# A change to a kernel

A Trainium2 kernel in Tile for eight cores. Each change is traced through the code before it is run; then its result is given, and at the end why.

## The inputs

From the reference program:

~~~python
kernel_name = 'mk_audio_tower_d1_tok_aud1d512_r4_1fe26c'
~~~

The reference program's inputs, by name, type and shape, before any split over the cores:

~~~text
x: bfloat16 [64, 5000]
L0_tok_weight: bfloat16 [16, 5000, 128]
L0_tok_bias: bfloat16 [16, 128]
L0_tok_mask: bfloat16 [5000, 128]
L0_attn_gamma: bfloat16 [128]
L0_attn_w_qkv: bfloat16 [128, 1536]
L0_attn_b_qkv: bfloat16 [1536]
L0_attn_w_a: bfloat16 [128, 512]
L0_attn_b_a: bfloat16 [512]
L0_attn_w_out: bfloat16 [512, 128]
L0_attn_b_out: bfloat16 [128]
L0_ffn_Ws: bfloat16 [128, 8]
L0_ffn_bs: bfloat16 [8]
L0_ffn_W1: bfloat16 [8, 128, 512]
L0_ffn_b1: bfloat16 [8, 512]
L0_ffn_W2: bfloat16 [8, 512, 128]
L0_ffn_b2: bfloat16 [8, 128]
~~~

## The kernel

This version passes the check below.

~~~python
import concourse.bass as bass
import concourse.tile as tile
from concourse import mybir
from concourse.masks import make_identity
BF = mybir.dt.bfloat16
F32 = mybir.dt.float32
U32 = mybir.dt.uint32
ALU = mybir.AluOpType
ACTF = mybir.ActivationFunctionType
PSUM = bass.MemoryType.PSUM
ALL = [list(range(8))]
G8 = ("core_a", "core_b", "hbm")
CH = 5
NQ = 125
QA = 112
E = 16
B = 64
T = 128
GROUPS = (3, 3, 3, 3, 2, 1, 1)
def input_shard_spec():
    return {
        "x": (None, G8),
        "L0_tok_weight": (None, G8, None),
        "L0_tok_mask": (G8, None),
    }
def after(tc, dma, inst, why):
    tc.add_manual_dep(dma.ins, inst.ins.name,
                      mybir.DependencyInfo(mybir.DependencyClass.Sync, mybir.DependencyReason.DATA), reason=why)
def kernel(tc, ins, outs):
    nc = tc.nc
    x, W, mask = ins["x"], ins["L0_tok_weight"], ins["L0_tok_mask"]
    out = outs[0]
    W1, W2 = ins["L0_ffn_W1"], ins["L0_ffn_W2"]
    flat = "p a b -> p (a b)"
    with tc.sbuf_pool(name="sb", bufs=1) as sb, tc.tile_pool(name="ps", bufs=1, space=PSUM) as ps:
        xs = sb.tile([B, NQ * CH], BF, name="xs")
        nc.sync.dma_start(out=xs[:], in_=x[:, :])
        mk = sb.tile([128, CH * 128], BF, name="mk")
        mview = mask[:, :].rearrange("(q c) p -> q (c p)", c=CH)
        nc.sync.dma_start(out=mk[:QA], in_=mview[:QA])
        nc.scalar.dma_start(out=mk[QA:NQ], in_=mview[QA:])
        wv = W[:, :, :].rearrange("e (q c) p -> q e (c p)", c=CH)
        wt = sb.tile([128, E, CH * 128], BF, name="wt")
        nc.scalar.dma_start(out=wt[QA:NQ], in_=wv[QA:])
        e0 = 0
        for n in GROUPS:
            nc.sync.dma_start(out=wt[:QA, e0:e0 + n], in_=wv[:QA, e0:e0 + n])
            e0 += n
        wa = sb.tile([128, 512], BF, name="wa")
        nc.sync.dma_start(out=wa[:], in_=ins["L0_attn_w_a"][:, :])
        wqkv = sb.tile([128, 1536], BF, name="wqkv")
        nc.sync.dma_start(out=wqkv[:], in_=ins["L0_attn_w_qkv"][:, :])
        rows = sb.tile([1, 1536 + 512 + 128 + 8 + 128], BF, name="rows")
        off = {}
        o = 0
        for nm, n in (("L0_attn_b_qkv", 1536), ("L0_attn_b_a", 512), ("L0_attn_b_out", 128),
                      ("L0_ffn_bs", 8), ("L0_attn_gamma", 128)):
            nc.gpsimd.dma_start(out=rows[:, o:o + n], in_=ins[nm][:].unsqueeze(0))
            off[nm] = o
            o += n
        def row(nm, a, n):
            return rows[:, off[nm] + a:off[nm] + a + n]
        tb = sb.tile([E, 128], BF, name="tb")
        nc.gpsimd.dma_start(out=tb[:], in_=ins["L0_tok_bias"][:, :])
        wsr = sb.tile([128, 8], BF, name="wsr")
        nc.gpsimd.dma_start(out=wsr[:], in_=ins["L0_ffn_Ws"][:, :])
        b1 = sb.tile([8, 512], BF, name="b1")
        nc.gpsimd.dma_start(out=b1[:], in_=ins["L0_ffn_b1"][:, :])
        b2 = sb.tile([8, 128], BF, name="b2")
        nc.gpsimd.dma_start(out=b2[:], in_=ins["L0_ffn_b2"][:, :])
        ident = sb.tile([128, 128], BF, name="ident")
        make_identity(nc, ident[:])
        warm = sb.tile([128, 1], F32, name="warm")
        one1 = sb.tile([128, 1], F32, name="one1")
        nc.vector.memset(one1[:], 1.0)
        nc.scalar.activation(out=warm[:], in_=one1[:], func=ACTF.Sqrt)
        cm = sb.tile([128, 4, 16], BF, name="cm")
        nc.gpsimd.memset(cm[:], 1.0)
        for g in range(2):
            v = cm[g * 64:(g + 1) * 64]
            nc.gpsimd.affine_select(out=v, in_=v, compare_op=ALU.is_ge, fill=0.0, base=0,
                                    pattern=[[16, 4], [1, 16]], channel_multiplier=-1)
            nc.gpsimd.affine_select(out=v, in_=v, compare_op=ALU.is_ge, fill=0.0, base=0,
                                    pattern=[[-16, 4], [0, 16]], channel_multiplier=1)
        ones = sb.tile([1, 128], BF, name="ones")
        nc.gpsimd.memset(ones[:], 1.0)
        sel = sb.tile([E, 8, E], BF, name="sel")
        nc.gpsimd.tensor_copy(out=sel[:], in_=ident[:E, :E].unsqueeze(1).to_broadcast([E, 8, E]))
        d0 = sb.tile([128, 16, 16], F32, name="d0")
        nc.gpsimd.memset(d0[:], 1.0)
        nc.gpsimd.memset(d0[:, :, 0:1], 0.0)
        epsb = sb.tile([128, 1], F32, name="epsb")
        nc.gpsimd.memset(epsb[:], 1e-5)
        cen = sb.tile([128, 128], BF, name="cen")
        nc.gpsimd.tensor_scalar(out=cen[:], in0=ident[:], scalar1=-1.0 / 128.0, scalar2=None, op0=ALU.add)
        io8 = sb.tile([128, 8], F32, name="io8")
        nc.gpsimd.iota(io8[:], pattern=[[1, 8]], base=0, channel_multiplier=0,
                       allow_small_or_imprecise_dtypes=True)
        dia = sb.tile([128, 8, 128], BF, name="dia")
        nc.gpsimd.memset(dia[:], -1.0)
        for e in range(8):
            nc.gpsimd.affine_select(out=dia[:, e], in_=dia[:, e], compare_op=ALU.not_equal, fill=float(e), base=0,
                                    pattern=[[-1, 128]], channel_multiplier=1)
        onesq = sb.tile([128, 128], BF, name="onesq")
        nc.gpsimd.memset(onesq[:], 1.0)
        xtp = ps.tile([128, CH, B], BF, name="xtp", tag="b0")
        xv = xs[:].rearrange("b (q c) -> b c q", c=CH)
        for c in range(CH):
            nc.tensor.transpose(xtp[:NQ, c], xv[:, c], ident[:B, :B])
        xt = sb.tile([128, CH, B], BF, name="xt")
        nc.vector.tensor_copy(out=xt[:NQ], in_=xtp[:NQ])
        hp = [ps.tile([128, 8, B], F32, name=f"hp{i}", tag=f"b{1 + i}") for i in range(2)]
        e0 = 0
        for gi, n in enumerate(GROUPS):
            wm = sb.tile([128, n, CH * 128], BF, name=f"wm{gi}")
            nc.vector.tensor_tensor(out=wm[:NQ], in0=wt[:NQ, e0:e0 + n],
                                    in1=mk[:NQ].unsqueeze(1).to_broadcast([NQ, n, CH * 128]), op=ALU.mult)
            for k in range(n):
                e = e0 + k
                for c in range(CH):
                    nc.tensor.matmul(hp[e // 8][:, e % 8], wm[:NQ, k, c * 128:(c + 1) * 128], xt[:NQ, c],
                                     start=(e % 8 == 0 and c == 0), stop=(e % 8 == 7 and c == CH - 1),
                                     skip_group_check=True)
            e0 += n
        mine = sb.tile([128, B, E], BF, name="mine")
        recv = sb.tile([128, 8 * T], BF, name="recv")
        nc.scalar.copy(out=mine[:, :, 0:8].rearrange("p b e -> p e b"), in_=hp[0][:])
        nc.scalar.copy(out=mine[:, :B // 2, 8:].rearrange("p b e -> p e b"), in_=hp[1][:, :, :B // 2])
        nc.vector.tensor_copy(out=mine[:, B // 2:, 8:].rearrange("p b e -> p e b"), in_=hp[1][:, :, B // 2:])
        with tc.collective(replica_groups=ALL, shared_outs=[recv[:]], sems=1) as cc:
            (rs,) = cc.sems
            inc = cc.remote_dma_broadcast_einops(recv[:], mine[:].rearrange("p b e -> p (b e)"), remote_sem=rs,
                                                 rearrange="R p (S t) -> S p (R t)")
            cc.wait_inc(rs, inc, acquire=[recv[:]])
        qp = ps.tile([128, 4, 128], F32, name="qp", tag="b3")
        kp = ps.tile([128, 4, 128], F32, name="kp", tag="b4")
        ap_ = ps.tile([128, 4, 128], F32, name="ap_", tag="b5")
        vp = ps.tile([128, 512], F32, name="vp", tag="b6")
        for pt, nm, base in ((ap_, "L0_attn_b_a", 0), (kp, "L0_attn_b_qkv", 512), (qp, "L0_attn_b_qkv", 0)):
            for c in range(4):
                nc.tensor.matmul(pt[:, c], row(nm, base + c * 128, 128), ones[:], start=(c == 0), stop=False,
                                 skip_group_check=True)
        nc.tensor.matmul(vp[:], ones[:], row("L0_attn_b_qkv", 1024, 512), start=True, stop=False)
        gp = ps.tile([128, 32], F32, name="gp", tag="b0")
        nc.tensor.matmul(gp[:, 0:1], row("L0_attn_gamma", 0, 128), ones[:, :1], start=True, stop=False,
                         skip_group_check=True)
        nc.tensor.matmul(gp[:, 8:16], ones[:], row("L0_ffn_bs", 0, 8), start=False, stop=False, skip_group_check=True)
        nc.tensor.matmul(gp[:, 16:24], cen[:], wsr[:], start=False, stop=True, skip_group_check=True)
        gam = sb.tile([128, 1], F32, name="gam")
        nc.vector.tensor_copy(out=gam[:], in_=gp[:, 0:1])
        bsb = sb.tile([128, 8], F32, name="bsb")
        nc.vector.tensor_copy(out=bsb[:], in_=gp[:, 8:16])
        wsc = sb.tile([128, 8], BF, name="wsc")
        nc.vector.tensor_copy(out=wsc[:], in_=gp[:, 16:24])
        h = ps.tile([128, 128], F32, name="h", tag="b7")
        nc.tensor.matmul(h[:], sel[:].rearrange("k a b -> k (a b)"), tb[:], start=True, stop=False)
        for r in range(8):
            nc.tensor.matmul(h[:], recv[:, r * T:(r + 1) * T], ident[:], start=False, stop=(r == 7))
        st = sb.tile([128, 6], F32, name="st")
        mv = sb.tile([128, 2], F32, name="mv")
        bn1 = nc.vector.bn_stats(out=st[:], in_=h[:])
        nc.vector.bn_aggr(out=mv[:], in_=st[:])
        cv = sb.tile([128, 1], F32, name="cv")
        nc.vector.tensor_scalar(out=cv[:], in0=mv[:, 1:2], scalar1=1e-5 * 1e-24 / 128.0, scalar2=None, op0=ALU.max)
        sd = sb.tile([128, 1], F32, name="sd")
        nc.scalar.activation(out=sd[:], in_=cv[:], func=ACTF.Sqrt)
        sc = sb.tile([128, 1], F32, name="sc")
        nc.vector.reciprocal(out=sc[:], in_=sd[:])
        warm2 = sb.tile([128, 1], F32, name="warm2")
        nc.scalar.activation(out=warm2[:], in_=sd[:], func=ACTF.Ln)
        xh = sb.tile([128, 128], BF, name="xh")
        nc.vector.tensor_scalar(out=xh[:], in0=h[:], scalar1=mv[:, 0:1], scalar2=sc[:],
                                op0=ALU.subtract, op1=ALU.mult)
        xhp = ps.tile([128, 128], BF, name="xhp", tag="b0")
        nc.tensor.transpose(xhp[:], xh[:], ident[:])
        xT = sb.tile([128, 128], BF, name="xT")
        nc.vector.tensor_scalar(out=xT[:], in0=xhp[:], scalar1=gam[:], scalar2=None, op0=ALU.mult)
        wo = sb.tile([128, 4, 128], BF, name="wo")
        after(tc, nc.sync.dma_start(out=wo[:], in_=ins["L0_attn_w_out"][:, :].rearrange("(c p) d -> p c d", p=128)),
              bn1, "behind the exchange")
        w1 = sb.tile([128, 8, 512], BF, name="w1")
        w2 = sb.tile([128, 8, 4, 128], BF, name="w2")
        w1v = W1[:, :, :].rearrange("e d f -> d e f")
        w2v = W2[:, :, :].rearrange("e (p c) d -> p e c d", c=4)
        for i in range(2):
            after(tc, nc.sync.dma_start(out=w1[:, i * 4:(i + 1) * 4], in_=w1v[:, i * 4:(i + 1) * 4]),
                  bn1, "behind the exchange")
        for i in range(2):
            after(tc, nc.sync.dma_start(out=w2[:, i * 4:(i + 1) * 4], in_=w2v[:, i * 4:(i + 1) * 4]),
                  bn1, "behind the exchange")
        for c in range(4):
            nc.tensor.matmul(ap_[:, c], wa[:, c * 128:(c + 1) * 128], xT[:], start=False, stop=(c == 3),
                             skip_group_check=True)
        for c in range(4):
            nc.tensor.matmul(kp[:, c], wqkv[:, 512 + c * 128:512 + (c + 1) * 128], xT[:], start=False, stop=(c == 3),
                             skip_group_check=True)
        for c in range(4):
            nc.tensor.matmul(qp[:, c], wqkv[:, c * 128:(c + 1) * 128], xT[:], start=False, stop=(c == 3),
                             skip_group_check=True)
        nc.tensor.matmul(vp[:], xT[:], wqkv[:, 1024:1536], start=False, stop=True)
        nc.tensor.matmul(h[:], ones[:], row("L0_attn_b_out", 0, 128), start=False, stop=False, skip_group_check=True)
        u = sb.tile([128, 4, 128], F32, name="u")
        uc = sb.tile([128, 4, 128], F32, name="uc")
        la = sb.tile([128, 4, 128], F32, name="la")
        L = sb.tile([128, 4, 128], F32, name="L")
        ac = sb.tile([128, 4, 128], F32, name="ac")
        ai = sb.tile([128, 4, 128], F32, name="ai")
        qs = sb.tile([128, 4, 128], BF, name="qs")
        ks = sb.tile([128, 4, 128], BF, name="ks")
        vs = sb.tile([128, 512], BF, name="vs")
        HALF = [slice(0, 2), slice(2, 4)]
        for s in HALF:
            nc.scalar.activation(out=u[:, s], in_=ap_[:, s], func=ACTF.Exp, scale=-1.0)
            nc.vector.tensor_scalar(out=uc[:, s], in0=u[:, s], scalar1=1e10 - 1.0, scalar2=None, op0=ALU.min)
            nc.scalar.activation(out=la[:, s], in_=uc[:, s], func=ACTF.Ln, bias=1.0)
            nc.vector.tensor_tensor_scan(out=L[:, s].rearrange(flat), data0=d0[:].rearrange(flat),
                                         data1=la[:, s].rearrange(flat), initial=0.0, op0=ALU.mult, op1=ALU.add)
        nc.scalar.copy(out=vs[:], in_=vp[:])
        for s in HALF:
            nc.scalar.activation(out=ac[:, s], in_=L[:, s], func=ACTF.Exp, scale=-1.0)
            nc.scalar.activation(out=ai[:, s], in_=L[:, s], func=ACTF.Exp)
            nc.vector.scalar_tensor_tensor(out=qs[:, s], in0=qp[:, s], scalar=0.125, in1=ac[:, s],
                                           op0=ALU.mult, op1=ALU.mult)
            nc.vector.scalar_tensor_tensor(out=ks[:, s], in0=ai[:, s], scalar=1e8, in1=kp[:, s],
                                           op0=ALU.min, op1=ALU.mult)
        cmv = cm[:].rearrange(flat).unsqueeze(1).to_broadcast([128, 4, 64])
        at = []
        for par in range(2):
            s = ps.tile([128, 4, 64], F32, name=f"s{par}", tag=f"b{1 + par}")
            lo = par * 64
            for c in range(4):
                for g in range(2):
                    tk = slice(g * 64, (g + 1) * 64)
                    nc.tensor.matmul(s[tk, c], ks[lo:lo + 64, c, tk], qs[lo:lo + 64, c, tk], start=True, stop=True)
            a = sb.tile([128, 4, 64], BF, name=f"at{par}")
            nc.vector.tensor_tensor(out=a[:], in0=s[:], in1=cmv, op=ALU.mult)
            at.append(a)
        os_ = sb.tile([128, 4, 128], BF, name="os_")
        for g in range(2):
            tk = slice(g * 64, (g + 1) * 64)
            op_ = ps.tile([128, 4, 64], F32, name=f"op{g}", tag=f"b{3 + g}")
            for c in range(4):
                for par in range(2):
                    hd = 2 * c + par
                    nc.tensor.matmul(op_[par * 64:(par + 1) * 64, c], vs[tk, hd * 64:(hd + 1) * 64], at[par][tk, c],
                                     start=True, stop=True)
            if g == 0:
                nc.scalar.copy(out=os_[:, :, tk], in_=op_[:])
            else:
                nc.vector.tensor_copy(out=os_[:, :, tk], in_=op_[:])
        for c in range(4):
            nc.tensor.matmul(h[:], os_[:, c], wo[:, c], start=False, stop=(c == 3), skip_group_check=True)
        hb = sb.tile([128, 128], BF, name="hb")
        nc.scalar.copy(out=hb[:], in_=h[:])
        st2 = sb.tile([128, 6], F32, name="st2")
        mv2 = sb.tile([128, 2], F32, name="mv2")
        nc.vector.bn_stats(out=st2[:], in_=h[:])
        nc.vector.bn_aggr(out=mv2[:], in_=st2[:])
        ln2 = sb.tile([128, 1], F32, name="ln2")
        nc.scalar.activation(out=ln2[:], in_=mv2[:, 1:2], func=ACTF.Ln, bias=epsb[:])
        rs2 = sb.tile([128, 1], F32, name="rs2")
        nc.scalar.activation(out=rs2[:], in_=ln2[:], func=ACTF.Exp, scale=-0.5)
        warm3 = sb.tile([128, 1], F32, name="warm3")
        nc.scalar.activation(out=warm3[:], in_=rs2[:], func=ACTF.Gelu)
        hTp = ps.tile([128, 128], BF, name="hTp", tag="b0")
        nc.tensor.transpose(hTp[:], hb[:], ident[:])
        hT = sb.tile([128, 128], BF, name="hT")
        nc.vector.tensor_copy(out=hT[:], in_=hTp[:])
        rl = ps.tile([128, 8], F32, name="rl", tag="b5")
        nc.tensor.matmul(rl[:], hT[:], wsc[:], start=True, stop=True)
        lgs = sb.tile([128, 8], F32, name="lgs")
        nc.vector.scalar_tensor_tensor(out=lgs[:], in0=rl[:], scalar=rs2[:], in1=bsb[:], op0=ALU.mult, op1=ALU.add)
        m8 = sb.tile([128, 8], F32, name="m8")
        nc.vector.max(out=m8[:], in_=lgs[:])
        i8 = sb.tile([128, 8], U32, name="i8")
        nc.vector.max_index(out=i8[:], in_max=m8[:], in_values=lgs[:])
        idf = sb.tile([128, 1], F32, name="idf")
        nc.vector.tensor_copy(out=idf[:], in_=i8[:, 0:1])
        x2 = sb.tile([128, 128], BF, name="x2")
        nc.vector.tensor_scalar(out=x2[:], in0=h[:], scalar1=mv2[:, 0:1], scalar2=rs2[:],
                                op0=ALU.subtract, op1=ALU.mult)
        D = sb.tile([128, 8, 128], BF, name="D")
        nc.vector.tensor_scalar(out=D[:], in0=dia[:], scalar1=idf[:], scalar2=None, op0=ALU.is_equal)
        ohb = sb.tile([128, 8], BF, name="ohb")
        nc.vector.tensor_scalar(out=ohb[:], in0=io8[:], scalar1=idf[:], scalar2=None, op0=ALU.is_equal)
        xm = sb.tile([128, 8, 128], BF, name="xm")
        for i in range(2):
            xmp = ps.tile([128, 512], F32, name=f"xmp{i}", tag=f"b{1 + i}")
            nc.tensor.matmul(xmp[:], x2[:], D[:, i * 4:(i + 1) * 4].rearrange(flat), start=True, stop=True)
            if i == 0:
                nc.vector.tensor_copy(out=xm[:, i * 4:(i + 1) * 4].rearrange(flat), in_=xmp[:])
            else:
                nc.scalar.copy(out=xm[:, i * 4:(i + 1) * 4].rearrange(flat), in_=xmp[:])
        ohp = ps.tile([8, 128], BF, name="ohp", tag="b0")
        nc.tensor.transpose(ohp[:], ohb[:], ident[:])
        ohT = sb.tile([8, 128], BF, name="ohT")
        nc.vector.tensor_copy(out=ohT[:], in_=ohp[:])
        obc = sb.tile([128, 8, 128], BF, name="obc")
        for i in range(2):
            obp = ps.tile([128, 512], F32, name=f"obp{i}", tag=f"b{3 + i}")
            nc.tensor.matmul(obp[:], onesq[:], D[:, i * 4:(i + 1) * 4].rearrange(flat), start=True, stop=True)
            if i == 0:
                nc.vector.tensor_copy(out=obc[:, i * 4:(i + 1) * 4].rearrange(flat), in_=obp[:])
            else:
                nc.scalar.copy(out=obc[:, i * 4:(i + 1) * 4].rearrange(flat), in_=obp[:])
        y = ps.tile([128, 128], F32, name="y", tag="b1")
        gts = []
        for c in range(4):
            zp = ps.tile([128, 128], F32, name=f"zp{c}", tag=f"b{5 + c % 2}")
            for e in range(8):
                nc.tensor.matmul(zp[:], w1[:, e, bass.ds(c, 128, step=4)], xm[:, e], start=(e == 0), stop=False)
            nc.tensor.matmul(zp[:], b1[:, bass.ds(c, 128, step=4)], ohT[:], start=False, stop=True)
            gt_ = sb.tile([128, 128], BF, name=f"g{c}")
            nc.scalar.activation(out=gt_[:], in_=zp[:], func=ACTF.Gelu)
            gm = sb.tile([128, 8, 128], BF, name=f"gm{c}")
            nc.vector.tensor_tensor(out=gm[:], in0=obc[:], in1=gt_[:].unsqueeze(1).to_broadcast([128, 8, 128]), op=ALU.mult)
            gts.append(gm)
        nc.tensor.matmul(y[:], ohT[:], b2[:], start=True, stop=False)
        for c in range(4):
            for e in range(8):
                nc.tensor.matmul(y[:], gts[c][:, e], w2[:, e, c], start=False, stop=(c == 3 and e == 7))
        sh = sb.tile([128, 8], F32, name="sh")
        nc.vector.tensor_scalar(out=sh[:], in0=lgs[:], scalar1=m8[:, 0:1], scalar2=None, op0=ALU.subtract)
        th = sb.tile([128, 8], F32, name="th")
        nc.scalar.activation(out=th[:], in_=sh[:], func=ACTF.Tanh, scale=0.5)
        den = sb.tile([128, 8], F32, name="den")
        nc.vector.tensor_scalar(out=den[:], in0=th[:], scalar1=-1.0, scalar2=1.0, op0=ALU.mult, op1=ALU.add)
        rden = sb.tile([128, 8], F32, name="rden")
        nc.vector.reciprocal(out=rden[:], in_=den[:])
        ex = sb.tile([128, 8], F32, name="ex")
        nc.vector.scalar_tensor_tensor(out=ex[:], in0=th[:], scalar=1.0, in1=rden[:], op0=ALU.add, op1=ALU.mult)
        ssum = sb.tile([128, 1], F32, name="ssum")
        nc.vector.tensor_reduce(out=ssum[:], in_=ex[:], axis=mybir.AxisListType.X, op=ALU.add)
        pm = sb.tile([128, 1], F32, name="pm")
        nc.vector.reciprocal(out=pm[:], in_=ssum[:])
        h2s = sb.tile([128, 128], F32, name="h2s")
        nc.scalar.copy(out=h2s[:], in_=h[:])
        fin = sb.tile([128, 128], BF, name="fin")
        nc.vector.scalar_tensor_tensor(out=fin[:], in0=y[:], scalar=pm[:], in1=h2s[:], op0=ALU.mult, op1=ALU.add)
        allr = sb.tile([128, 8 * 128], BF, name="allr")
        with tc.collective(replica_groups=ALL, shared_outs=[allr[:]], sems=1) as cc:
            (rs,) = cc.sems
            inc = cc.remote_dma_broadcast_einops(allr[:], fin[:], remote_sem=rs,
                                                 repeat="R (a b) p -> S (R a) (b p)", sizes={"b": 8})
            cc.wait_inc(rs, inc, acquire=[allr[:]])
        nc.sync.dma_start(out=out[:, :, :].rearrange("b e p -> (b e p)").rearrange("(q f) -> q f", q=128), in_=allr[:])
~~~

## The check

Each version is built for the chip and then run in the instruction-level simulator with its race detector on. The run must end, and the outputs must be finite and agree with the reference within bounds. A version can fail by a data race, a semaphore race, a deadlock, NaN or inf, wrong values, a read of memory that it has not written, or a refusal by the build. The simulator fills memory that was never written with NaN and refuses most reads of bytes that still belong to an earlier tile. Tile gives a tile its slot at its first write; tiles of one tag take their slots in the order in which the code first writes them, while other ready work may be reordered; a deadlock over slots is found when the kernel is built.

## Change 1, to the kernel above

~~~diff
--- before.py
+++ after.py
@@ -16,7 +16,8 @@
 E = 16
 B = 64
 T = 128
-GROUPS = (3, 3, 3, 3, 2, 1, 1)
+GROUPS = (1, 3, 3, 3, 3, 1, 1, 1)
+BANKS = ((0, 8), (8, 14), (14, 16))
 def input_shard_spec():
     return {
         "x": (None, G8),
@@ -33,14 +34,15 @@
     W1, W2 = ins["L0_ffn_W1"], ins["L0_ffn_W2"]
     flat = "p a b -> p (a b)"
     with tc.sbuf_pool(name="sb", bufs=1) as sb, tc.tile_pool(name="ps", bufs=1, space=PSUM) as ps:
+        nc.scalar.preload_act_table_set("natural_log_exp_and_others")
+        wv = W[:, :, :].rearrange("e (q c) p -> q e (c p)", c=CH)
+        mview = mask[:, :].rearrange("(q c) p -> q (c p)", c=CH)
+        wt = sb.tile([128, E, CH * 128], BF, name="wt")
+        mk = sb.tile([128, CH * 128], BF, name="mk")
         xs = sb.tile([B, NQ * CH], BF, name="xs")
-        nc.sync.dma_start(out=xs[:], in_=x[:, :])
-        mk = sb.tile([128, CH * 128], BF, name="mk")
-        mview = mask[:, :].rearrange("(q c) p -> q (c p)", c=CH)
+        nc.scalar.dma_start(out=xs[:], in_=x[:, :])
         nc.sync.dma_start(out=mk[:QA], in_=mview[:QA])
         nc.scalar.dma_start(out=mk[QA:NQ], in_=mview[QA:])
-        wv = W[:, :, :].rearrange("e (q c) p -> q e (c p)", c=CH)
-        wt = sb.tile([128, E, CH * 128], BF, name="wt")
         nc.scalar.dma_start(out=wt[QA:NQ], in_=wv[QA:])
         e0 = 0
         for n in GROUPS:
@@ -50,49 +52,48 @@
         nc.sync.dma_start(out=wa[:], in_=ins["L0_attn_w_a"][:, :])
         wqkv = sb.tile([128, 1536], BF, name="wqkv")
         nc.sync.dma_start(out=wqkv[:], in_=ins["L0_attn_w_qkv"][:, :])
+        tb = sb.tile([E, 128], BF, name="tb")
+        nc.scalar.dma_start(out=tb[:], in_=ins["L0_tok_bias"][:, :])
         rows = sb.tile([1, 1536 + 512 + 128 + 8 + 128], BF, name="rows")
         off = {}
         o = 0
         for nm, n in (("L0_attn_b_qkv", 1536), ("L0_attn_b_a", 512), ("L0_attn_b_out", 128),
                       ("L0_ffn_bs", 8), ("L0_attn_gamma", 128)):
-            nc.gpsimd.dma_start(out=rows[:, o:o + n], in_=ins[nm][:].unsqueeze(0))
+            nc.scalar.dma_start(out=rows[:, o:o + n], in_=ins[nm][:].unsqueeze(0))
             off[nm] = o
             o += n
         def row(nm, a, n):
             return rows[:, off[nm] + a:off[nm] + a + n]
-        tb = sb.tile([E, 128], BF, name="tb")
-        nc.gpsimd.dma_start(out=tb[:], in_=ins["L0_tok_bias"][:, :])
         wsr = sb.tile([128, 8], BF, name="wsr")
-        nc.gpsimd.dma_start(out=wsr[:], in_=ins["L0_ffn_Ws"][:, :])
+        nc.scalar.dma_start(out=wsr[:], in_=ins["L0_ffn_Ws"][:, :])
         b1 = sb.tile([8, 512], BF, name="b1")
-        nc.gpsimd.dma_start(out=b1[:], in_=ins["L0_ffn_b1"][:, :])
+        nc.scalar.dma_start(out=b1[:], in_=ins["L0_ffn_b1"][:, :])
         b2 = sb.tile([8, 128], BF, name="b2")
-        nc.gpsimd.dma_start(out=b2[:], in_=ins["L0_ffn_b2"][:, :])
+        nc.scalar.dma_start(out=b2[:], in_=ins["L0_ffn_b2"][:, :])
         ident = sb.tile([128, 128], BF, name="ident")
         make_identity(nc, ident[:])
-        warm = sb.tile([128, 1], F32, name="warm")
-        one1 = sb.tile([128, 1], F32, name="one1")
-        nc.vector.memset(one1[:], 1.0)
-        nc.scalar.activation(out=warm[:], in_=one1[:], func=ACTF.Sqrt)
-        cm = sb.tile([128, 4, 16], BF, name="cm")
-        nc.gpsimd.memset(cm[:], 1.0)
-        for g in range(2):
-            v = cm[g * 64:(g + 1) * 64]
-            nc.gpsimd.affine_select(out=v, in_=v, compare_op=ALU.is_ge, fill=0.0, base=0,
-                                    pattern=[[16, 4], [1, 16]], channel_multiplier=-1)
-            nc.gpsimd.affine_select(out=v, in_=v, compare_op=ALU.is_ge, fill=0.0, base=0,
-                                    pattern=[[-16, 4], [0, 16]], channel_multiplier=1)
         ones = sb.tile([1, 128], BF, name="ones")
         nc.gpsimd.memset(ones[:], 1.0)
         sel = sb.tile([E, 8, E], BF, name="sel")
         nc.gpsimd.tensor_copy(out=sel[:], in_=ident[:E, :E].unsqueeze(1).to_broadcast([E, 8, E]))
-        d0 = sb.tile([128, 16, 16], F32, name="d0")
-        nc.gpsimd.memset(d0[:], 1.0)
-        nc.gpsimd.memset(d0[:, :, 0:1], 0.0)
+        cen = sb.tile([128, 128], BF, name="cen")
+        nc.gpsimd.tensor_scalar(out=cen[:], in0=ident[:], scalar1=-1.0 / 128.0, scalar2=None, op0=ALU.add)
+        avg = sb.tile([128, 128], BF, name="avg")
+        nc.gpsimd.memset(avg[:], 1.0 / 128.0)
+        tiny = sb.tile([128, 1], F32, name="tiny")
+        nc.gpsimd.memset(tiny[:], 1e-36)
         epsb = sb.tile([128, 1], F32, name="epsb")
         nc.gpsimd.memset(epsb[:], 1e-5)
-        cen = sb.tile([128, 128], BF, name="cen")
-        nc.gpsimd.tensor_scalar(out=cen[:], in0=ident[:], scalar1=-1.0 / 128.0, scalar2=None, op0=ALU.add)
+        tri = sb.tile([128, 8, 16], BF, name="tri")
+        nc.gpsimd.memset(tri[:], 1.0)
+        nc.gpsimd.affine_select(out=tri[:], in_=tri[:], compare_op=ALU.is_ge, fill=0.0, base=0,
+                                pattern=[[16, 8], [1, 16]], channel_multiplier=-1)
+        nc.gpsimd.affine_select(out=tri[:], in_=tri[:], compare_op=ALU.is_ge, fill=0.0, base=0,
+                                pattern=[[-16, 8], [0, 16]], channel_multiplier=1)
+        cm = sb.tile([128, 64], BF, name="cm")
+        trif = tri[:].rearrange(flat)
+        for g in range(2):
+            nc.gpsimd.tensor_copy(out=cm[g * 64:(g + 1) * 64], in_=trif[g * 64:(g + 1) * 64, g * 64:(g + 1) * 64])
         io8 = sb.tile([128, 8], F32, name="io8")
         nc.gpsimd.iota(io8[:], pattern=[[1, 8]], base=0, channel_multiplier=0,
                        allow_small_or_imprecise_dtypes=True)
@@ -101,96 +102,100 @@
         for e in range(8):
             nc.gpsimd.affine_select(out=dia[:, e], in_=dia[:, e], compare_op=ALU.not_equal, fill=float(e), base=0,
                                     pattern=[[-1, 128]], channel_multiplier=1)
-        onesq = sb.tile([128, 128], BF, name="onesq")
-        nc.gpsimd.memset(onesq[:], 1.0)
         xtp = ps.tile([128, CH, B], BF, name="xtp", tag="b0")
         xv = xs[:].rearrange("b (q c) -> b c q", c=CH)
         for c in range(CH):
             nc.tensor.transpose(xtp[:NQ, c], xv[:, c], ident[:B, :B])
         xt = sb.tile([128, CH, B], BF, name="xt")
         nc.vector.tensor_copy(out=xt[:NQ], in_=xtp[:NQ])
-        hp = [ps.tile([128, 8, B], F32, name=f"hp{i}", tag=f"b{1 + i}") for i in range(2)]
+        hp = [ps.tile([128, b - a, B], F32, name=f"hp{i}", tag=t)
+              for i, ((a, b), t) in enumerate(zip(BANKS, ("b1", "b2", "b3")))]
+        mine = sb.tile([128, B, E], BF, name="mine")
+        recv = sb.tile([128, 8 * T], BF, name="recv")
         e0 = 0
+        bk = 0
         for gi, n in enumerate(GROUPS):
             wm = sb.tile([128, n, CH * 128], BF, name=f"wm{gi}")
-            nc.vector.tensor_tensor(out=wm[:NQ], in0=wt[:NQ, e0:e0 + n],
-                                    in1=mk[:NQ].unsqueeze(1).to_broadcast([NQ, n, CH * 128]), op=ALU.mult)
             for k in range(n):
                 e = e0 + k
+                nc.vector.tensor_tensor(out=wm[:NQ, k], in0=wt[:NQ, e], in1=mk[:NQ], op=ALU.mult)
+                a, b = BANKS[bk]
                 for c in range(CH):
-                    nc.tensor.matmul(hp[e // 8][:, e % 8], wm[:NQ, k, c * 128:(c + 1) * 128], xt[:NQ, c],
-                                     start=(e % 8 == 0 and c == 0), stop=(e % 8 == 7 and c == CH - 1),
+                    nc.tensor.matmul(hp[bk][:, e - a], wm[:NQ, k, c * 128:(c + 1) * 128], xt[:NQ, c],
+                                     start=(e == a and c == 0), stop=(e == b - 1 and c == CH - 1),
                                      skip_group_check=True)
+                if e == b - 1:
+                    dst = mine[:, :, a:b].rearrange("p b e -> p e b")
+                    if bk < 2:
+                        nc.scalar.copy(out=dst, in_=hp[bk][:])
+                    else:
+                        nc.vector.tensor_copy(out=dst, in_=hp[bk][:])
+                    bk += 1
             e0 += n
-        mine = sb.tile([128, B, E], BF, name="mine")
-        recv = sb.tile([128, 8 * T], BF, name="recv")
-        nc.scalar.copy(out=mine[:, :, 0:8].rearrange("p b e -> p e b"), in_=hp[0][:])
-        nc.scalar.copy(out=mine[:, :B // 2, 8:].rearrange("p b e -> p e b"), in_=hp[1][:, :, :B // 2])
-        nc.vector.tensor_copy(out=mine[:, B // 2:, 8:].rearrange("p b e -> p e b"), in_=hp[1][:, :, B // 2:])
         with tc.collective(replica_groups=ALL, shared_outs=[recv[:]], sems=1) as cc:
             (rs,) = cc.sems
             inc = cc.remote_dma_broadcast_einops(recv[:], mine[:].rearrange("p b e -> p (b e)"), remote_sem=rs,
                                                  rearrange="R p (S t) -> S p (R t)")
             cc.wait_inc(rs, inc, acquire=[recv[:]])
-        qp = ps.tile([128, 4, 128], F32, name="qp", tag="b3")
-        kp = ps.tile([128, 4, 128], F32, name="kp", tag="b4")
-        ap_ = ps.tile([128, 4, 128], F32, name="ap_", tag="b5")
-        vp = ps.tile([128, 512], F32, name="vp", tag="b6")
-        for pt, nm, base in ((ap_, "L0_attn_b_a", 0), (kp, "L0_attn_b_qkv", 512), (qp, "L0_attn_b_qkv", 0)):
-            for c in range(4):
-                nc.tensor.matmul(pt[:, c], row(nm, base + c * 128, 128), ones[:], start=(c == 0), stop=False,
-                                 skip_group_check=True)
-        nc.tensor.matmul(vp[:], ones[:], row("L0_attn_b_qkv", 1024, 512), start=True, stop=False)
+        bt = sb.tile([128, 128], BF, name="bt")
+        btp = ps.tile([128, 128], F32, name="btp", tag="b5")
+        nc.tensor.matmul(btp[:], tb[:], sel[:].rearrange("k a b -> k (a b)"), start=True, stop=True)
+        nc.scalar.copy(out=bt[:], in_=btp[:])
         gp = ps.tile([128, 32], F32, name="gp", tag="b0")
         nc.tensor.matmul(gp[:, 0:1], row("L0_attn_gamma", 0, 128), ones[:, :1], start=True, stop=False,
                          skip_group_check=True)
         nc.tensor.matmul(gp[:, 8:16], ones[:], row("L0_ffn_bs", 0, 8), start=False, stop=False, skip_group_check=True)
         nc.tensor.matmul(gp[:, 16:24], cen[:], wsr[:], start=False, stop=True, skip_group_check=True)
-        gam = sb.tile([128, 1], F32, name="gam")
-        nc.vector.tensor_copy(out=gam[:], in_=gp[:, 0:1])
-        bsb = sb.tile([128, 8], F32, name="bsb")
-        nc.vector.tensor_copy(out=bsb[:], in_=gp[:, 8:16])
-        wsc = sb.tile([128, 8], BF, name="wsc")
-        nc.vector.tensor_copy(out=wsc[:], in_=gp[:, 16:24])
-        h = ps.tile([128, 128], F32, name="h", tag="b7")
-        nc.tensor.matmul(h[:], sel[:].rearrange("k a b -> k (a b)"), tb[:], start=True, stop=False)
-        for r in range(8):
-            nc.tensor.matmul(h[:], recv[:, r * T:(r + 1) * T], ident[:], start=False, stop=(r == 7))
-        st = sb.tile([128, 6], F32, name="st")
-        mv = sb.tile([128, 2], F32, name="mv")
-        bn1 = nc.vector.bn_stats(out=st[:], in_=h[:])
-        nc.vector.bn_aggr(out=mv[:], in_=st[:])
-        cv = sb.tile([128, 1], F32, name="cv")
-        nc.vector.tensor_scalar(out=cv[:], in0=mv[:, 1:2], scalar1=1e-5 * 1e-24 / 128.0, scalar2=None, op0=ALU.max)
-        sd = sb.tile([128, 1], F32, name="sd")
-        nc.scalar.activation(out=sd[:], in_=cv[:], func=ACTF.Sqrt)
-        sc = sb.tile([128, 1], F32, name="sc")
-        nc.vector.reciprocal(out=sc[:], in_=sd[:])
-        warm2 = sb.tile([128, 1], F32, name="warm2")
-        nc.scalar.activation(out=warm2[:], in_=sd[:], func=ACTF.Ln)
-        xh = sb.tile([128, 128], BF, name="xh")
-        nc.vector.tensor_scalar(out=xh[:], in0=h[:], scalar1=mv[:, 0:1], scalar2=sc[:],
-                                op0=ALU.subtract, op1=ALU.mult)
-        xhp = ps.tile([128, 128], BF, name="xhp", tag="b0")
-        nc.tensor.transpose(xhp[:], xh[:], ident[:])
+        gps = sb.tile([128, 24], F32, name="gps")
+        nc.scalar.copy(out=gps[:], in_=gp[:, 0:24])
+        gam = gps[:, 0:1]
+        bsb = gps[:, 8:16]
+        wsc = sb.tile([128, 2, 8], BF, name="wsc")
+        nc.gpsimd.tensor_copy(out=wsc[:, 0], in_=gps[:, 16:24])
+        nc.gpsimd.tensor_tensor(out=wsc[:, 1], in0=gps[:, 16:24], in1=wsc[:, 0], op=ALU.subtract)
+        qp = ps.tile([128, 4, 128], F32, name="qp", tag="b3")
+        kp = ps.tile([128, 4, 128], F32, name="kp", tag="b4")
+        vp = ps.tile([128, 512], F32, name="vp", tag="b6")
+        az = ps.tile([128, 512], F32, name="az", tag="b1")
+        nc.tensor.matmul(vp[:], ones[:], row("L0_attn_b_qkv", 1024, 512), start=True, stop=False)
+        for c in range(4):
+            nc.tensor.matmul(kp[:, c], row("L0_attn_b_qkv", 512 + c * 128, 128), ones[:], start=(c == 0), stop=False,
+                             skip_group_check=True)
+        nc.tensor.matmul(az[:], ones[:], row("L0_attn_b_a", 0, 512), start=True, stop=False)
+        for c in range(4):
+            nc.tensor.matmul(qp[:, c], row("L0_attn_b_qkv", c * 128, 128), ones[:], start=(c == 0), stop=False,
+                             skip_group_check=True)
+        blocks = [bt[:]] + [recv[:, r * T:(r + 1) * T] for r in range(8)]
+        hc = ps.tile([128, 128], F32, name="hc", tag="b5")
+        for i, blk in enumerate(blocks):
+            red = nc.tensor.matmul(hc[:], cen[:], blk, start=(i == 0), stop=(i == 8))
+        sq = sb.tile([128, 128], BF, name="sq")
+        nc.scalar.activation(out=sq[:], in_=hc[:], func=ACTF.Square)
+        gh = sb.tile([128, 128], F32, name="gh")
+        nc.vector.tensor_scalar(out=gh[:], in0=hc[:], scalar1=gam, scalar2=None, op0=ALU.mult)
+        var = ps.tile([128, 128], F32, name="var", tag="b0")
+        nc.tensor.matmul(var[:], avg[:], sq[:], start=True, stop=True)
+        lv = sb.tile([128, 128], F32, name="lv")
+        nc.scalar.activation(out=lv[:], in_=var[:], func=ACTF.Ln, bias=tiny[:])
+        sbc = sb.tile([128, 128], F32, name="sbc")
+        nc.scalar.activation(out=sbc[:], in_=lv[:], func=ACTF.Exp, scale=-0.5)
         xT = sb.tile([128, 128], BF, name="xT")
-        nc.vector.tensor_scalar(out=xT[:], in0=xhp[:], scalar1=gam[:], scalar2=None, op0=ALU.mult)
+        nc.vector.scalar_tensor_tensor(out=xT[:], in0=sbc[:], scalar=(1e-5 * 1e-24 / 128.0) ** -0.5, in1=gh[:],
+                                       op0=ALU.min, op1=ALU.mult)
         wo = sb.tile([128, 4, 128], BF, name="wo")
         after(tc, nc.sync.dma_start(out=wo[:], in_=ins["L0_attn_w_out"][:, :].rearrange("(c p) d -> p c d", p=128)),
-              bn1, "behind the exchange")
+              red, "behind the exchange")
         w1 = sb.tile([128, 8, 512], BF, name="w1")
         w2 = sb.tile([128, 8, 4, 128], BF, name="w2")
         w1v = W1[:, :, :].rearrange("e d f -> d e f")
         w2v = W2[:, :, :].rearrange("e (p c) d -> p e c d", c=4)
         for i in range(2):
             after(tc, nc.sync.dma_start(out=w1[:, i * 4:(i + 1) * 4], in_=w1v[:, i * 4:(i + 1) * 4]),
-                  bn1, "behind the exchange")
+                  red, "behind the exchange")
         for i in range(2):
             after(tc, nc.sync.dma_start(out=w2[:, i * 4:(i + 1) * 4], in_=w2v[:, i * 4:(i + 1) * 4]),
-                  bn1, "behind the exchange")
-        for c in range(4):
-            nc.tensor.matmul(ap_[:, c], wa[:, c * 128:(c + 1) * 128], xT[:], start=False, stop=(c == 3),
-                             skip_group_check=True)
+                  red, "behind the exchange")
+        nc.tensor.matmul(az[:], xT[:], wa[:], start=False, stop=True)
         for c in range(4):
             nc.tensor.matmul(kp[:, c], wqkv[:, 512 + c * 128:512 + (c + 1) * 128], xT[:], start=False, stop=(c == 3),
                              skip_group_check=True)
@@ -198,35 +203,45 @@
             nc.tensor.matmul(qp[:, c], wqkv[:, c * 128:(c + 1) * 128], xT[:], start=False, stop=(c == 3),
                              skip_group_check=True)
         nc.tensor.matmul(vp[:], xT[:], wqkv[:, 1024:1536], start=False, stop=True)
-        nc.tensor.matmul(h[:], ones[:], row("L0_attn_b_out", 0, 128), start=False, stop=False, skip_group_check=True)
-        u = sb.tile([128, 4, 128], F32, name="u")
-        uc = sb.tile([128, 4, 128], F32, name="uc")
-        la = sb.tile([128, 4, 128], F32, name="la")
-        L = sb.tile([128, 4, 128], F32, name="L")
+        h = ps.tile([128, 128], F32, name="h", tag="b7")
+        hT = ps.tile([128, 128], F32, name="hT", tag="b0")
+        for i, blk in enumerate(blocks):
+            nc.tensor.matmul(h[:], blk, ident[:], start=(i == 0), stop=False)
+            nc.tensor.matmul(hT[:], ident[:], blk, start=(i == 0), stop=False)
+        nc.tensor.matmul(h[:], ones[:], row("L0_attn_b_out", 0, 128), start=False, stop=False)
+        nc.tensor.matmul(hT[:], row("L0_attn_b_out", 0, 128), ones[:], start=False, stop=False)
+        u = sb.tile([128, 512], BF, name="u")
+        uc = sb.tile([128, 512], BF, name="uc")
+        la = sb.tile([128, 512], BF, name="la")
+        L = ps.tile([128, 4, 128], F32, name="L", tag="b2")
         ac = sb.tile([128, 4, 128], F32, name="ac")
         ai = sb.tile([128, 4, 128], F32, name="ai")
         qs = sb.tile([128, 4, 128], BF, name="qs")
         ks = sb.tile([128, 4, 128], BF, name="ks")
         vs = sb.tile([128, 512], BF, name="vs")
-        HALF = [slice(0, 2), slice(2, 4)]
-        for s in HALF:
-            nc.scalar.activation(out=u[:, s], in_=ap_[:, s], func=ACTF.Exp, scale=-1.0)
-            nc.vector.tensor_scalar(out=uc[:, s], in0=u[:, s], scalar1=1e10 - 1.0, scalar2=None, op0=ALU.min)
-            nc.scalar.activation(out=la[:, s], in_=uc[:, s], func=ACTF.Ln, bias=1.0)
-            nc.vector.tensor_tensor_scan(out=L[:, s].rearrange(flat), data0=d0[:].rearrange(flat),
-                                         data1=la[:, s].rearrange(flat), initial=0.0, op0=ALU.mult, op1=ALU.add)
-        nc.scalar.copy(out=vs[:], in_=vp[:])
-        for s in HALF:
+        for i in range(2):
+            f = slice(i * 256, (i + 1) * 256)
+            nc.scalar.activation(out=u[:, f], in_=az[:, f], func=ACTF.Exp, scale=-1.0)
+            nc.vector.tensor_scalar(out=uc[:, f], in0=u[:, f], scalar1=1e10 - 1.0, scalar2=None, op0=ALU.min)
+        for i in range(2):
+            f = slice(i * 256, (i + 1) * 256)
+            nc.scalar.activation(out=la[:, f], in_=uc[:, f], func=ACTF.Ln, bias=1.0)
+            for c in (2 * i, 2 * i + 1):
+                nc.tensor.matmul(L[:, c], la[:, c * 128:(c + 1) * 128], trif, start=(c == 0), stop=(c == 3),
+                                 skip_group_check=True)
+        for i in range(2):
+            s = slice(2 * i, 2 * i + 2)
+            nc.scalar.activation(out=ai[:, s], in_=L[:, s], func=ACTF.Exp)
+            nc.vector.scalar_tensor_tensor(out=ks[:, s], in0=ai[:, s], scalar=1e8, in1=kp[:, s],
+                                           op0=ALU.min, op1=ALU.mult)
             nc.scalar.activation(out=ac[:, s], in_=L[:, s], func=ACTF.Exp, scale=-1.0)
-            nc.scalar.activation(out=ai[:, s], in_=L[:, s], func=ACTF.Exp)
             nc.vector.scalar_tensor_tensor(out=qs[:, s], in0=qp[:, s], scalar=0.125, in1=ac[:, s],
                                            op0=ALU.mult, op1=ALU.mult)
-            nc.vector.scalar_tensor_tensor(out=ks[:, s], in0=ai[:, s], scalar=1e8, in1=kp[:, s],
-                                           op0=ALU.min, op1=ALU.mult)
-        cmv = cm[:].rearrange(flat).unsqueeze(1).to_broadcast([128, 4, 64])
+        nc.scalar.copy(out=vs[:], in_=vp[:])
+        cmv = cm[:].unsqueeze(1).to_broadcast([128, 4, 64])
         at = []
         for par in range(2):
-            s = ps.tile([128, 4, 64], F32, name=f"s{par}", tag=f"b{1 + par}")
+            s = ps.tile([128, 4, 64], F32, name=f"s{par}", tag=("b1", "b5")[par])
             lo = par * 64
             for c in range(4):
                 for g in range(2):
@@ -250,75 +265,77 @@
                 nc.vector.tensor_copy(out=os_[:, :, tk], in_=op_[:])
         for c in range(4):
             nc.tensor.matmul(h[:], os_[:, c], wo[:, c], start=False, stop=(c == 3), skip_group_check=True)
-        hb = sb.tile([128, 128], BF, name="hb")
-        nc.scalar.copy(out=hb[:], in_=h[:])
+        for c in range(4):
+            nc.tensor.matmul(hT[:], wo[:, c], os_[:, c], start=False, stop=(c == 3), skip_group_check=True)
         st2 = sb.tile([128, 6], F32, name="st2")
         mv2 = sb.tile([128, 2], F32, name="mv2")
         nc.vector.bn_stats(out=st2[:], in_=h[:])
         nc.vector.bn_aggr(out=mv2[:], in_=st2[:])
         ln2 = sb.tile([128, 1], F32, name="ln2")
+        rs2 = sb.tile([128, 1], F32, name="rs2")
+        hh = sb.tile([128, 128], BF, name="hh")
+        hl = sb.tile([128, 128], BF, name="hl")
+        nc.scalar.copy(out=hh[:], in_=hT[:])
         nc.scalar.activation(out=ln2[:], in_=mv2[:, 1:2], func=ACTF.Ln, bias=epsb[:])
-        rs2 = sb.tile([128, 1], F32, name="rs2")
         nc.scalar.activation(out=rs2[:], in_=ln2[:], func=ACTF.Exp, scale=-0.5)
-        warm3 = sb.tile([128, 1], F32, name="warm3")
-        nc.scalar.activation(out=warm3[:], in_=rs2[:], func=ACTF.Gelu)
-        hTp = ps.tile([128, 128], BF, name="hTp", tag="b0")
-        nc.tensor.transpose(hTp[:], hb[:], ident[:])
-        hT = sb.tile([128, 128], BF, name="hT")
-        nc.vector.tensor_copy(out=hT[:], in_=hTp[:])
+        nc.vector.tensor_tensor(out=hl[:], in0=hT[:], in1=hh[:], op=ALU.subtract)
         rl = ps.tile([128, 8], F32, name="rl", tag="b5")
-        nc.tensor.matmul(rl[:], hT[:], wsc[:], start=True, stop=True)
+        nc.tensor.matmul(rl[:], hh[:], wsc[:, 0], start=True, stop=False)
+        nc.tensor.matmul(rl[:], hh[:], wsc[:, 1], start=False, stop=False)
+        nc.tensor.matmul(rl[:], hl[:], wsc[:, 0], start=False, stop=True)
         lgs = sb.tile([128, 8], F32, name="lgs")
-        nc.vector.scalar_tensor_tensor(out=lgs[:], in0=rl[:], scalar=rs2[:], in1=bsb[:], op0=ALU.mult, op1=ALU.add)
+        nc.vector.scalar_tensor_tensor(out=lgs[:], in0=rl[:], scalar=rs2[:], in1=bsb, op0=ALU.mult, op1=ALU.add)
         m8 = sb.tile([128, 8], F32, name="m8")
         nc.vector.max(out=m8[:], in_=lgs[:])
         i8 = sb.tile([128, 8], U32, name="i8")
         nc.vector.max_index(out=i8[:], in_max=m8[:], in_values=lgs[:])
         idf = sb.tile([128, 1], F32, name="idf")
         nc.vector.tensor_copy(out=idf[:], in_=i8[:, 0:1])
+        nmr = sb.tile([128, 1], F32, name="nmr")
+        nc.gpsimd.tensor_scalar(out=nmr[:], in0=mv2[:, 0:1], scalar1=rs2[:], scalar2=-1.0, op0=ALU.mult, op1=ALU.mult)
         x2 = sb.tile([128, 128], BF, name="x2")
-        nc.vector.tensor_scalar(out=x2[:], in0=h[:], scalar1=mv2[:, 0:1], scalar2=rs2[:],
-                                op0=ALU.subtract, op1=ALU.mult)
+        nc.scalar.activation(out=x2[:], in_=h[:], func=ACTF.Identity, scale=rs2[:], bias=nmr[:])
+        nc.scalar.preload_act_table(ACTF.Gelu)
         D = sb.tile([128, 8, 128], BF, name="D")
-        nc.vector.tensor_scalar(out=D[:], in0=dia[:], scalar1=idf[:], scalar2=None, op0=ALU.is_equal)
+        xm = sb.tile([128, 8, 128], BF, name="xm")
+        for i in range(2):
+            ee = slice(i * 4, (i + 1) * 4)
+            nc.vector.tensor_scalar(out=D[:, ee], in0=dia[:, ee], scalar1=idf[:], scalar2=None, op0=ALU.is_equal)
+            xmp = ps.tile([128, 512], F32, name=f"xmp{i}", tag=f"b{1 + i}")
+            nc.tensor.matmul(xmp[:], x2[:], D[:, ee].rearrange(flat), start=True, stop=True)
+            if i == 0:
+                nc.scalar.copy(out=xm[:, ee].rearrange(flat), in_=xmp[:])
+            else:
+                nc.vector.tensor_copy(out=xm[:, ee].rearrange(flat), in_=xmp[:])
         ohb = sb.tile([128, 8], BF, name="ohb")
-        nc.vector.tensor_scalar(out=ohb[:], in0=io8[:], scalar1=idf[:], scalar2=None, op0=ALU.is_equal)
-        xm = sb.tile([128, 8, 128], BF, name="xm")
-        for i in range(2):
-            xmp = ps.tile([128, 512], F32, name=f"xmp{i}", tag=f"b{1 + i}")
-            nc.tensor.matmul(xmp[:], x2[:], D[:, i * 4:(i + 1) * 4].rearrange(flat), start=True, stop=True)
-            if i == 0:
-                nc.vector.tensor_copy(out=xm[:, i * 4:(i + 1) * 4].rearrange(flat), in_=xmp[:])
-            else:
-                nc.scalar.copy(out=xm[:, i * 4:(i + 1) * 4].rearrange(flat), in_=xmp[:])
+        nc.gpsimd.tensor_scalar(out=ohb[:], in0=io8[:], scalar1=idf[:], scalar2=None, op0=ALU.is_equal)
         ohp = ps.tile([8, 128], BF, name="ohp", tag="b0")
         nc.tensor.transpose(ohp[:], ohb[:], ident[:])
         ohT = sb.tile([8, 128], BF, name="ohT")
         nc.vector.tensor_copy(out=ohT[:], in_=ohp[:])
-        obc = sb.tile([128, 8, 128], BF, name="obc")
-        for i in range(2):
-            obp = ps.tile([128, 512], F32, name=f"obp{i}", tag=f"b{3 + i}")
-            nc.tensor.matmul(obp[:], onesq[:], D[:, i * 4:(i + 1) * 4].rearrange(flat), start=True, stop=True)
-            if i == 0:
-                nc.vector.tensor_copy(out=obc[:, i * 4:(i + 1) * 4].rearrange(flat), in_=obp[:])
-            else:
-                nc.scalar.copy(out=obc[:, i * 4:(i + 1) * 4].rearrange(flat), in_=obp[:])
-        y = ps.tile([128, 128], F32, name="y", tag="b1")
+        zs = [ps.tile([128, 128], F32, name=f"z{c}", tag=f"b{3 + c}") for c in range(4)]
+        for c in range(4):
+            for e in range(4):
+                nc.tensor.matmul(zs[c][:], w1[:, e, bass.ds(c, 128, step=4)], xm[:, e], start=(e == 0), stop=False)
         gts = []
         for c in range(4):
-            zp = ps.tile([128, 128], F32, name=f"zp{c}", tag=f"b{5 + c % 2}")
-            for e in range(8):
-                nc.tensor.matmul(zp[:], w1[:, e, bass.ds(c, 128, step=4)], xm[:, e], start=(e == 0), stop=False)
-            nc.tensor.matmul(zp[:], b1[:, bass.ds(c, 128, step=4)], ohT[:], start=False, stop=True)
+            nc.tensor.matmul(zs[c][:], b1[:, bass.ds(c, 128, step=4)], ohT[:], start=False, stop=False)
+            for e in range(4, 8):
+                nc.tensor.matmul(zs[c][:], w1[:, e, bass.ds(c, 128, step=4)], xm[:, e], start=False, stop=(e == 7))
             gt_ = sb.tile([128, 128], BF, name=f"g{c}")
-            nc.scalar.activation(out=gt_[:], in_=zp[:], func=ACTF.Gelu)
-            gm = sb.tile([128, 8, 128], BF, name=f"gm{c}")
-            nc.vector.tensor_tensor(out=gm[:], in0=obc[:], in1=gt_[:].unsqueeze(1).to_broadcast([128, 8, 128]), op=ALU.mult)
-            gts.append(gm)
+            nc.scalar.activation(out=gt_[:], in_=zs[c][:], func=ACTF.Gelu)
+            gts.append(gt_)
+        y = ps.tile([128, 128], F32, name="y", tag="b0")
         nc.tensor.matmul(y[:], ohT[:], b2[:], start=True, stop=False)
-        for c in range(4):
-            for e in range(8):
-                nc.tensor.matmul(y[:], gts[c][:, e], w2[:, e, c], start=False, stop=(c == 3 and e == 7))
+        ya = [ps.tile([128, 4, 128], F32, name=f"ya{i}", tag=f"b{1 + i}") for i in range(2)]
+        yb = sb.tile([128, 8, 128], BF, name="yb")
+        for i, c in ((0, 0), (0, 1), (0, 2), (1, 0), (1, 1), (1, 2), (0, 3), (1, 3)):
+            nc.tensor.matmul(ya[i][:], gts[c][:], w2[:, i * 4:(i + 1) * 4, c], start=(c == 0), stop=(c == 3))
+        for i in range(2):
+            nc.scalar.copy(out=yb[:, i * 4:i * 4 + 2], in_=ya[i][:, 0:2])
+            nc.vector.tensor_copy(out=yb[:, i * 4 + 2:i * 4 + 4], in_=ya[i][:, 2:4])
+        for e in range(8):
+            nc.tensor.matmul(y[:], D[:, e], yb[:, e], start=False, stop=(e == 7))
         sh = sb.tile([128, 8], F32, name="sh")
         nc.vector.tensor_scalar(out=sh[:], in0=lgs[:], scalar1=m8[:, 0:1], scalar2=None, op0=ALU.subtract)
         th = sb.tile([128, 8], F32, name="th")
~~~

### Trace

1. The diff, hunk by hunk.
 - `GROUPS` becomes eight groups; `BANKS` splits 16 planes 8/6/2.
 - An activation table preload is added; small loads move from gpsimd to scalar queues; `xs` moves to scalar.
 - Constants: `avg`, `tiny`, `tri` and a [128, 64] `cm` arrive; `d0`, `onesq`, `warm`, `one1` leave.
 - Masking becomes one product per plane; `hp` uses tags b1, b2, b3; evacuation moves inside the loop.
 - `bt`/`btp` (b5) are new. `gp` (b0) is evacuated by one copy into `gps`; `gam` and `bsb` become slices of it; `wsc` gains a low half.
 - `az` (b1) replaces `ap_`; `hc` (b5), `var` (b0), `lv`, `sbc` replace the bn_stats norm.
 - `h` (b7) and `hT` (b0) are built later; `L` (b2) becomes a matmul by `trif`.
 - Router: `hh`, `hl`, three matmuls into `rl` (b5). `x2` moves to scalar. `D` is halved, `obc` goes.
 - FFN: `zs` on b3..b6, `ya` on b1/b2, `yb`, then `y` on b0.

2. Group arithmetic. 1+3+3+3+3+1+1+1 = 16. With `BANKS`, e=0 has bk=0, a=0, start at c=0. At e=7, `e == b - 1`, the copy of `hp[0]` issues and bk=1. At e=8, a=8, column 0, start again; e=13 closes bank 1; e=14 opens `hp[2]` and e=15 closes it. Bytes: 8*64*4 = 2048, 6*64*4 = 1536, 2*64*4 = 512. Each is within one 2 KiB bank, and `mine[:, :, a:b]` covers 0..16. After e=15 bk=3 but no trip follows to index it.

3. Does each start flag damage another group? Within `hp[bk]` only the first matmul clears; later planes find clear bits and overwrite, then accumulate over c. The Trainium skill's PSUM page states exactly this per-bank clearing. `h` and `hT` interleave their matmuls but sit on b7 and b0, so neither start clears the other.

4. Tags. b0 runs xtp, gp, var, hT, ohp, y; b1 runs hp0, az, s0, xmp0, ya0; b2 hp1, L, xmp1, ya1; b3 hp2, qp, op0, z0; b4 kp, op1, z1; b5 btp, hc, s1, rl, z2; b6 vp, z3. For b0, `hT` is first written after `lv` reads `var`, and `ohp` after `hl` reads `hT`; the readers precede the successor in code. For b5, `hc` has readers `sq` and `gh`, both before `s1`. No successor's first write is needed by a predecessor's reader, so no cycle over slots shows.

5. The constants. `tri` keeps 16a+b-p >= 0 and p-16a >= 0: source token p is in the same 16-token block and no later than the target. `L[:, c]` = la block transposed times `trif`, giving [feature, token] prefix sums inside 16-token blocks, as the scan with `d0` did. `cm` takes the diagonal 64x64 squares of `trif`, matching the old mask. `la` in BF costs accuracy, but `ac` and `ai` use the same `L`, so most of the error cancels in scores.

6. Who writes the bytes behind `gps`? The read is `nc.scalar.copy(out=gps[:], in_=gp[:, 0:24])`, 24 fp32 columns on 128 partitions, bytes 0..95 of the bank. The writers of `gp` are three matmuls:
 - `gp[:, 0:1]`: column 0, bytes 0..3.
 - `gp[:, 8:16]`: columns 8..15, bytes 32..63.
 - `gp[:, 16:24]`: columns 16..23, bytes 64..95.
 Columns 1..7, bytes 4..31, have no writer under the name `gp`. Could the first matmul's `start=True` zero them? The PSUM page says a `first_mm` clears only the bits over the bank and leaves bytes the matmul does not write with their old data. So no value is placed there.

7. What lies in bytes 4..31 at that read? Tag b0 was last held by `xtp`, [128, 5, 64] BF, 640 bytes per partition, written on the first 125 partitions by the transposes. Bytes 4..31 on those partitions are still `xtp` data; on partitions 125..127 nothing was ever written. The old code read `gp[:, 0:1]`, `gp[:, 8:16]` and `gp[:, 16:24]` separately and never touched the gap. Does it matter that later users take only `gps[:, 0:1]`, `8:16` and `16:24`? For values it does not, but the check refuses the read itself when bytes still belong to an earlier tile. The copy is unconditional, so every schedule reaches it on each core.

8. The remaining norm chain. `hc` = cen times each block, summed over 9, is the centred transpose; `var` averages its squares over partitions and broadcasts. `tiny` 1e-36 keeps Ln off zero, and the min with (7.8e-32)^-0.5, about 3.6e15, replaces the old floor. `gh` reads `gam` from column 0, a written column.

9. Router and operands. `nmr`, `ohb` and both `wsc` instructions on gpsimd read only SBUF tiles (`mv2`, `rs2`, `io8`, `idf`, `gps`, `wsc`), so the no-PSUM rule for that engine is kept. `rl` sums hh·w0 + hh·w1 + hl·w0 on one group. `hl` reads one PSUM input, `hT`, with `hh` in SBUF.

10. FFN tail. `ya[i]` has [128, 4, 128] fp32 = 2048 bytes; c order for each i is 0, 1, 2, 3, so start and stop fall right. `D[:, e]` is a diagonal that keeps tokens whose expert is e, so `y` sums the chosen expert's row. The two-engine evacuation of one `ya` bank carries the ordinary same-bank dependency. Names removed (`obc`, `onesq`, `ap_`, `d0`, `warm`) have no reader left in the printed lines.

11. Weighing. Banks, tags, start flags and operands close. The one fault is the 24-column copy over a gap of seven columns, certain on any schedule and ahead of the attention part. No race, slot cycle or build rule in the printed lines ranks before it. The forecast is a refused read of PSUM bytes that `gp` never wrote, which still hold `xtp`.

Verdict before the run: it reads memory that it has not written, or goes out of bounds (chance of passing: 5 in 100).

### Result

The version read memory that it had not written, or went out of bounds.

~~~text
concourse.bass_interp.WorkerFailure: Worker process crashed during simulation: 1 (exit code 1), 2 (exit code 1), 3 (exit code 1), 4 (exit code 1), 5 (exit code 1), 6 (exit code 1), 7 (exit code 1), 8 (exit code 1)
Worker 1 raised RuntimeError: Attempt to read data for psum tensor gp_313 (id: 6) accessed memory that's potentially conflicting with
- xtp_184 (line 105, id: 1)
(The other workers' errors are in this exception's `raised`, and on stderr.)
~~~

## Trying a fix

Steps 6 and 7 found this fault: the message's `gp_313` against `xtp_184` is the 24-column copy crossing unwritten columns 1..7. A repair must make the copied range fully written; moving gamma to column 7 and copying 7..23 keeps the single evacuation.

~~~diff
--- before.py
+++ after.py
@@ -143,11 +143,11 @@
         nc.scalar.copy(out=bt[:], in_=btp[:])
         gp = ps.tile([128, 32], F32, name="gp", tag="b0")
-        nc.tensor.matmul(gp[:, 0:1], row("L0_attn_gamma", 0, 128), ones[:, :1], start=True, stop=False,
+        nc.tensor.matmul(gp[:, 7:8], row("L0_attn_gamma", 0, 128), ones[:, :1], start=True, stop=False,
                          skip_group_check=True)
         nc.tensor.matmul(gp[:, 8:16], ones[:], row("L0_ffn_bs", 0, 8), start=False, stop=False, skip_group_check=True)
         nc.tensor.matmul(gp[:, 16:24], cen[:], wsr[:], start=False, stop=True, skip_group_check=True)
         gps = sb.tile([128, 24], F32, name="gps")
-        nc.scalar.copy(out=gps[:], in_=gp[:, 0:24])
-        gam = gps[:, 0:1]
+        nc.scalar.copy(out=gps[:, 7:24], in_=gp[:, 7:24])
+        gam = gps[:, 7:8]
         bsb = gps[:, 8:16]
         wsc = sb.tile([128, 2, 8], BF, name="wsc")
~~~

Columns 7, 8..15 and 16..23 each have a matmul over all 128 partitions, so the copy meets no byte of `xtp`. The first matmul still clears the bank's bits, and `gam`, `bsb` and `wsc` read only copied columns. Other PSUM tiles are written over the ranges read. The remaining risk is hidden: BF `u` and `la`, or the reworked norm, might leave values out of bounds. That risk is modest. Chance of passing: 88 in 100.

The patched version stopped with an error in the simulator.

~~~text
concourse.bass_interp.WorkerFailure: Worker process crashed during simulation: 1 (exit code 1), 2 (exit code 1), 3 (exit code 1), 4 (exit code 1), 5 (exit code 1), 6 (exit code 1), 7 (exit code 1), 8 (exit code 1)
Worker 1 raised RuntimeError: Attempt to read from psum tensor h_376 but that data is in the middle of an accumulation group.
(The other workers' errors are in this exception's `raised`, and on stderr.)
~~~

### A second try, on top of the first

The first fault is gone: the run passes the `gp` copy, and another fault that it hid now shows. `h_376` is read inside an open accumulation group. Its first matmul, `start=(i == 0)`, opens the group without `skip_group_check`; the blocks and the `L0_attn_b_out` matmul all have `stop=False`. Only the `os_` matmul with `stop=(c == 3)` ends it, and that one has `skip_group_check=True`, so its stop likely does not close the checked group. Formerly the `recv` loop closed it at `stop=(r == 7)`, and only later additions were skipped. The change dropped that close. `bn_stats` then reads `h`. `hT` has the same pattern. One repair is to have the stop checked; dropping both exemptions supplies it without loosening a check.

~~~diff
--- before.py
+++ after.py
@@ -265,7 +265,7 @@
                 nc.vector.tensor_copy(out=os_[:, :, tk], in_=op_[:])
         for c in range(4):
-            nc.tensor.matmul(h[:], os_[:, c], wo[:, c], start=False, stop=(c == 3), skip_group_check=True)
-        for c in range(4):
-            nc.tensor.matmul(hT[:], wo[:, c], os_[:, c], start=False, stop=(c == 3), skip_group_check=True)
+            nc.tensor.matmul(h[:], os_[:, c], wo[:, c], start=False, stop=(c == 3))
+        for c in range(4):
+            nc.tensor.matmul(hT[:], wo[:, c], os_[:, c], start=False, stop=(c == 3))
         st2 = sb.tile([128, 6], F32, name="st2")
         mv2 = sb.tile([128, 2], F32, name="mv2")
~~~

Both groups now open, continue and stop under the same check, over the same full [128, 128] range in banks of their own, as `vp` and `az` already do. No other printed group mixes the two kinds: `kp`, `qp`, `gp` and `L` skip throughout, while `zs`, `ya`, `y` and `rl` never skip. What remains is the later part, not yet run: the router and the output values with BF `u` and `la`. Chance of passing: 87 in 100.

The patched version passed the check.

The run confirms that both reads are now accepted and that the outputs agree within bounds; the patched version was not run on a chip. The first patch gives every copied column a writer. The second only quiets the check: the matmuls keep their operands, `start` and `stop`, and the program computes the same as before. Nothing of the change is given up. No run tested the `hT` line alone. The first try named only the output values as the remaining risk; what stopped its run was the open group of `h`, and the values proved to be within bounds.

## Why change 1 failed

The deciding rule is the check's statement: most reads of bytes that still belong to an earlier tile are refused, and this copy's read is one of them. The PSUM page of the Trainium skill adds that `first_mm` clears bits, not data. Before the change, three separate copies each read only columns that a matmul had written.

The second rule comes from the two later runs. The simulator refuses a read of PSUM data whose accumulation group is open, and a stop on a matmul with `skip_group_check=True` did not close a group that was opened under the check. Before the change, the last `recv` matmul closed it under the check, ahead of every read of `h`. By the same page `last_mm` has no observable effect on hardware, so this objection too is the checker's.

On a chip only the checker's objection remains: later lines use only `gps[:, 0:1]`, `gps[:, 8:16]` and `gps[:, 16:24]`, so stale columns would be copied and never used (not run).

The trace in hindsight. The forecast was right, by the real cause of the first failure. Steps 6 and 7 decided it: the 24-column read set against three writers, and `xtp` as the previous holder of b0.

Step 11's "The one fault" was false. The run after the first patch met a second one, the open accumulation group of `h`. Step 3 looked at the start flags of `h` and `hT` and at their banks, but did not follow which matmul stops each group, or whether that matmul is under the same check as the one that starts it.

Step 4's tag lists recount correctly against the code. Step 2's bytes, 2048, 1536 and 512, recount too. Step 5's "most of the error cancels in scores" is an unproved estimate. The patched version keeps the bf16 `la` and agrees with the reference within bounds, which shows that the error is tolerable and not that it cancels.

To carry over. To compare before merging: when several narrow PSUM reads are merged into one wide copy, add up the columns written through the tile and compare them with the columns the copy reads; the bytes of a gap either still belong to an earlier tile or were never written, and the check accepts neither. When an accumulation group is rebuilt, find the matmul that stops it before the first read, and see that it stands under the same group check as the one that starts it.
